# A change to a kernel

A Trainium2 kernel in raw Bass. Each change is traced through the code before it is run; then its result is given, and at the end why.

## The inputs

From the reference program:

~~~python
kernel_name = 'mk_gnn_ffn_d2_gnn_r16_41ebc5'
~~~

The reference program's inputs, by name, type and shape:

~~~text
x: float32 [6250, 256]
src: int32 [100000]
dst: int32 [100000]
edge_weight: float32 [100000]
L0_gnn_weight_l: float32 [256, 256]
L0_gnn_bias_l: float32 [256]
L0_gnn_weight_r: float32 [256, 256]
L0_gnn_bias_r: float32 [256]
L0_ffn_Wr: float32 [256, 8]
L0_ffn_br: float32 [8]
L0_ffn_W1: float32 [8, 256, 256]
L0_ffn_b1: float32 [8, 256]
L0_ffn_g1: float32 [8, 256]
L0_ffn_be1: float32 [8, 256]
L0_ffn_m1: float32 [8, 256]
L0_ffn_v1: float32 [8, 256]
L0_ffn_W2: float32 [8, 256, 256]
L0_ffn_b2: float32 [8, 256]
L0_ffn_g2: float32 [8, 256]
L0_ffn_be2: float32 [8, 256]
L0_ffn_m2: float32 [8, 256]
L0_ffn_v2: float32 [8, 256]
L0_ffn_Wo: float32 [8, 256, 256]
L0_ffn_bo: float32 [8, 256]
L1_gnn_weight: float32 [256, 256]
L1_gnn_bias: float32 [256]
L1_ffn_router_w: float32 [32, 256]
L1_ffn_router_b: float32 [32]
L1_ffn_W1: float32 [32, 256, 64]
L1_ffn_b1: float32 [32, 64]
L1_ffn_W2: float32 [32, 64, 256]
L1_ffn_b2: float32 [32, 256]
~~~

## The kernel

This version passes the check below. Parts that the changes do not touch are left out, as marked.

~~~python
from contextlib import ExitStack, contextmanager
import numpy as np
import concourse.bass as bass
from concourse import mybir
F32 = mybir.dt.float32
F32R = mybir.dt.float32r
BF16 = mybir.dt.bfloat16
I32 = mybir.dt.int32
U32 = mybir.dt.uint32
ALU = mybir.AluOpType
ACT = mybir.ActivationFunctionType
AX = mybir.AxisListType
P = 128
N_NODES = 6250
D = 256
F = D // P
E_EDGES = 100000
EXPERTS0 = 8
EXPERTS1 = 32
HID1 = 64
PAIRS = EXPERTS1 * HID1 // P
GT = 7
# ... lines 23 to 25 left out
W4 = 4 * P
U = 4
TABLES = (U, U)
EDGE_TILES = 784
E_PAD = EDGE_TILES * P
EGROUPS = EDGE_TILES // U
TR = EDGE_TILES // GT
# ... lines 33 to 40 stand in the diff
NG = -(-NTILES // GS)
FAR_BELOW = -1.0e38
# ... lines 43 to 49 stand in the diff
            return ctx.enter_context(nc.sbuf_tensor(name, shape, dt))
        lent = [None]
        def sem(name):
            if lent[0]:
                return lent[0].pop(0)
            return ctx.enter_context(nc.semaphore(name))
# ... lines 56 to 61 left out
        acc_tab = [[nc.dram_tensor(f"acc_tab{i}_{u}", (TABLE_ROWS, D), F32, kind="Internal").ap()
                    for u in range(TABLES[i])] for i in range(2)]
        ident = sb("ident", [P, P])
        lower = sb("lower", [P, P])
        dump_row = sb("dump_row", [P, 1])
        src_f = sb("src_f", [P, EDGE_TILES])
        dst_f = sb("dst_f", [P, EDGE_TILES])
        wgt_f = sb("wgt_f", [P, EDGE_TILES])
        win_i = sb("win_i", [1, EGROUPS], I32)
        rel_f = sb("rel_f", [P, EDGE_TILES])
        iota_w = sb("iota_w", [P, SPAN])
        apart = sb("apart", [1, 1], I32)
        bank = [ctx.enter_context(nc.psum_tensor(f"bank{i}", [P, 512], F32)) for i in range(8)]
        acc = sb("acc", [P, GT, D])
        part = sb("part", [P, GT, D])
        xn = sb("xn", [P, GT, D])
# ... lines 78 to 83 left out
        def wait_apart(eng, semaphore, value):
            eng.wait_ge(semaphore, value)
            eng.sem_inc(s_apart, 1)
        def node_rows(table, g):
            return table[bass.ds(g * (GT * P), GT * P), :].rearrange("(k p) d -> p k d", p=P)
        class LN:
            def __init__(s, n):
# ... lines 91 to 95 left out
                s.xn = sem(f"{n}_xn")
# ... lines 97 to 122 left out
        def ln_normalise(s, acc, xn, tiles):
            for k in tiles:
                nc.vector.tensor_scalar(xn[:, k, :], acc[:, k, :], mv[:, k, 0:1], rstd[:, k:k + 1],
                                        ALU.subtract, ALU.mult).then_inc(s.xn, 1)
        def ln_vector(dve, g, s, acc=acc, xn=xn):
# ... lines 128 to 135 left out
        def ln_transpose(pe, g, s, xn=xn):
# ... lines 137 to 145 left out
        with ExitStack() as c1:
# ... lines 147 to 170 left out
            with ExitStack() as cc, nc.Block() as block:
# ... lines 172 to 175 left out
                xnt = sb1("xnt", [P, F, GT * P])
# ... lines 177 to 181 left out
                iota_i = sb1("iota_i", [P, SPAN], I32)
                rel_n = sb1("rel_n", [P, EDGE_TILES])
                node_i = sb1("node_i", [P, EDGE_TILES], I32)
# ... lines 185 to 191 left out
                def _(pool):
# ... lines 193 to 195 left out
                    nc.gpsimd.affine_select(out=ident[:, :], in_=ident[:, :], compare_op=ALU.not_equal,
                                            fill=1.0, base=0, pattern=[[-1, P]],
                                            channel_multiplier=1).then_inc(s_const, 1)
                    nc.gpsimd.affine_select(out=lower[:, :], in_=lower[:, :], compare_op=ALU.is_gt,
                                            fill=0.0, base=0, pattern=[[-1, P]],
# ... lines 201 to 213 left out
                def _(sp):
                    for n, a in enumerate((src, dst, wgt)):
                        to = erow_i[:, n] if n < 2 else erow_i[:, n].bitcast(F32)
# ... lines 217 to 240 left out
                def _(act):
                    act.wait_ge(s_zero, 1)
                    act.dma_start(acc_tab[0][0][ROWS:TABLE_ROWS, :], zeros[:, 0:D]).then_inc(s_ezero, 16)
                    for u in range(1, TABLES[0]):
                        flat = acc_tab[0][u].rearrange("(p r) d -> p (r d)", p=P)
# ... lines 246 to 271 left out
                def _(pe):
# ... lines 273 to 309 left out
                def _(dve):
# ... lines 311 to 376 left out
        def edge_block(layer, gather_f, scatter_f, scatter_rows):
# ... lines 378 to 388 left out
            with ExitStack() as c2, nc.Block() as block:
# ... lines 390 to 392 left out
                row = [sb2(f"row{b}", [P, U * P], I32) for b in range(2)]
# ... lines 394 to 397 left out
                gidx = [sb2(f"gidx{b}", [P, U], I32) for b in range(2)]
# ... lines 399 to 410 left out
                def _(sp):
                    with sp.If(sp.value_load(apart[:, :], min_val=0, max_val=1) == 1):
                        if layer == 1:
                            sp.wait_ge(s_zero, 1)
                            sp.dma_start(tabs[0][ROWS:TABLE_ROWS, :], zeros[:, 0:D]).then_inc(s_clear, 16)
                            for u in range(1, U):
                                flat = tabs[u].rearrange("(p r) d -> p (r d)", p=P)
# ... lines 418 to 427 left out
                def _(dve):
# ... lines 429 to 463 left out
                def _(pool):
# ... lines 465 to 503 left out
                def _(pe):
# ... lines 505 to 517 left out
                def _(act):
# ... lines 519 to 530 left out
        with borrowed(pair0), ExitStack() as c2, nc.Block() as block:
# ... lines 532 to 665 left out
            def _(act):
# ... lines 667 to 711 left out
        with ExitStack() as c3, nc.Block() as block:
# ... lines 713 to 743 left out
            raw = [raws[:, :, b * D:(b + 1) * D] for b in range(3)]
# ... lines 745 to 781 left out
            def _(sp):
# ... lines 783 to 814 left out
            def _(pool):
# ... lines 816 to 824 left out
            def _(act):
# ... lines 826 to 851 left out
                def group(g, last):
                    def relus(l, j):
                        si, e = STEPS[j]
                        n = SUBS[si][1] * P
                        for m in range(F):
# ... lines 857 to 859 left out
                            nc.scalar.activation(rl[:, l, m, 0:n], bank[2 + 2 * l + m][:, 0:n], ACT.Relu,
                                                 bias=shf[:, l, e, m:m + 1],
# ... lines 862 to 903 left out
            def _(pe):
# ... lines 905 to 993 left out
            def _(dve):
# ... lines 995 to 1060 left out
                def group(g, last):
                    def lower_half(l, j):
                        n = SUBS[STEPS[j][0]][1] * P
                        dve.wait_ge(s_hi[l], g * NS + j + 1)
                        nc.vector.tensor_tensor(hlo[l][j % (2 - l)][:, :, 0:n], rl[:, l, :, 0:n],
                                                hhi[l][j % (2 - l)][:, :, 0:n].bitcast(F32),
                                                ALU.subtract).then_inc(s_lo[l], 1)
# ... lines 1068 to 1078 left out
                    for j in range(NS + 2):
# ... lines 1080 to 1089 left out
                        if not last:
                            if j == AHEAD:
                                dve.wait_ge(ln4.xn, g * GT)
# ... lines 1093 to 1103 left out
                    if not last:
                        dve.wait_ge(ln3.xn, (g + 2) * GT)
                    dve.wait_ge(s_out, g * OUTS + OUTS)
                    dve.wait_ge(s_lo[1], g * NS + NS)
                    ln_vector(dve, g, ln4, acc, xn4)
                    dve.wait_ge(ln4.xn, g * GT + GT)
                    nc.vector.tensor_tensor(acc[:, :, :], acc[:, :, :],
# ... lines 1111 to 1116 left out
                ln_vector(dve, 0, ln3, pre, xn)
# ... lines 1118 to 1124 left out
        with borrowed(pair1), ExitStack() as c4, nc.Block() as block:
            def sb4(name, shape, dt=F32):
                return c4.enter_context(nc.sbuf_tensor(name, shape, dt))
            s_got = [sem(f"n1_got{r}") for r in range(RING)]
            s_gidx = sem("n1_gidx")
# ... lines 1130 to 1142 left out
            s_tr = sem("n1_tr")
            s_xt = sem("n1_xt")
            s_xsplit = sem("n1_xsplit")
            s_log = sem("n1_log")
            s_pick = sem("n1_pick")
            s_oh = sem("n1_oh")
            s_ohtr = sem("n1_ohtr")
            s_oht = sem("n1_oht")
            s_wt = sem("n1_wt")
            s_wup = sem("n1_wup")
            s_wsplit = sem("n1_wsplit")
            s_sel = sem("n1_sel")
            s_selc = sem("n1_selc")
            s_h = sem("n1_h")
            s_r = sem("n1_r")
            s_used = sem("n1_used")
            s_y = sem("n1_y")
# ... lines 1160 to 1207 stand in the diff
            def edges_end(t):
                return min(t * U + U + 1, EGROUPS)
# ... lines 1210 to 1212 left out
            def step_at(s):
                return s - FIRST if 0 <= s - FIRST < NG * PAIRS else None
            def width(g):
                return min(GS, NTILES - g * GS)
            def node_tiles(s):
                t, r = divmod(s, U)
                pairs = ((t - 1, 0), (t, P)) if r == 0 else ((t, 0), (t + 1, P)) if r == U - 1 else ((t, 0),)
                return [(q, at) for q, at in pairs if 0 <= q < NTILES]
            def tile_bank(t):
                return bank[6 + t % 2][:, 0:D]
            def out_tile(k):
                return bank[4 + k // 2][:, (k % 2) * D:(k % 2) * D + D]
            def row(t):
                return rows[:, t % (3 * GS), :]
# ... lines 1227 to 1229 left out
            def _(pool):
                with pool.If(pool.value_load(apart[:, :], min_val=0, max_val=1) == 0):
                    nc.gpsimd.iota(iota_i[:, :], pattern=[[1, 2 * P]], base=0, channel_multiplier=0).then_inc(s_node, 1)
                    first = node_i[:, :].rearrange("p (t j) -> p t j", t=NTILES)
                    nc.gpsimd.iota(first[:, :, 0:REACH], pattern=[[P, NTILES], [0, REACH]], base=-P,
                                   channel_multiplier=0).then_inc(s_node, 1)
                    nc.gpsimd.iota(first[:, :, REACH:], pattern=[[P, NTILES], [0, EDGE_TILES // NTILES - REACH]],
                                   base=0, channel_multiplier=0).then_inc(s_node, 1)
                    pool.wait_ge(s_gidx, 1)
# ... lines 1239 to 1247 stand in the diff
                            wait_apart(pool, s_lo, s - RING + 1)
                        for u in range(U):
                            nc.gpsimd.indirect_dma_start(
                                got[:, s % RING, u, :], None, h_tab[1],
                                bass.IndirectOffsetOnAxis(gidx[:, s * U + u:s * U + u + 1], 0),
                                bounds_check=ROWS - 1, oob_is_err=True).then_inc(s_got[s % RING], 16)
            @block.sync
            def _(sp):
                with sp.If(sp.value_load(apart[:, :], min_val=0, max_val=1) == 0):
                    def tile_rows(table, g):
                        return table[g * W4:g * W4 + width(g) * P, :].rearrange("(k p) d -> p k d", p=P)
                    def group_rows(g):
                        return rows[:, g % 3 * GS:g % 3 * GS + width(g), :]
                    for g in range(NG + 2):
                        if g < NG:
                            if g:
                                wait_apart(sp, s_accin, g * 16)
                            if g >= 3:
# ... lines 1266 to 1279 stand in the diff
                    sp.wait_ge(s_st, 16 * NG)
            @block.scalar
            def _(act):
                with act.If(act.value_load(apart[:, :], min_val=0, max_val=1) == 0):
                    def messages(s):
                        act.wait_ge(s_got[s % RING], (s // RING + 1) * (16 * U))
                        for u in range(U):
                            c = s * U + u
                            last = nc.scalar.activation(got[:, s % RING, u, :], got[:, s % RING, u, :], ACT.Copy,
# ... lines 1289 to 1293 left out
                        nc.scalar.activation(mhi[:, s % 2, :, :], got[:, s % RING, :, :], ACT.Copy).then_inc(s_hi, 1)
                    messages(0)
                    for s in range(SLOTS):
                        if s + 1 < EGROUPS:
                            messages(s + 1)
                        n = step_at(s)
                        if n is not None:
                            g, q = divmod(n, PAIRS)
                            w = width(g) * P
# ... lines 1303 to 1310 stand in the diff
                            nc.scalar.activation(scale[:, t:t + 1], var[:, t:t + 1], ACT.Sqrt).then_inc(s_sd, 1)
                        t = tile_at(s, AT_TURN)
# ... lines 1313 to 1323 stand in the diff
                        t = tile_at(s, AT_MASK)
                        if t is not None:
                            b, at = group_slot(t)
# ... lines 1327 to 1340 stand in the diff
                    def edges(s):
                        for t, at in node_tiles(s):
# ... lines 1343 to 1346 left out
                        for u in range(U):
                            for t, at in node_tiles(s):
                                begins = u == 0 and s == max(t * U - 1, 0)
                                ends = u == U - 1 and s + 1 == edges_end(t)
                                lhs = hot[:, s % 2, u, at:at + P]
# ... lines 1352 to 1354 left out
                    def hidden(n):
                        g, q = divmod(n, PAIRS)
                        w = width(g) * P
                        if q == 0:
# ... lines 1359 to 1365 stand in the diff
                            hi_x, lo_x = xnh[:, g % 2, f, 0:w], xnl[:, g % 2, f, 0:w]
# ... lines 1367 to 1385 stand in the diff
                            edges(s)
                        t = tile_at(s, AT_TURN)
                        if t is not None:
                            pe.wait_ge(s_xn, t + 1)
# ... lines 1390 to 1404 stand in the diff
                        if t is not None:
                            pe.wait_ge(s_oh, t + 1)
                            nc.tensor.transpose(bank[3][0:EXPERTS1, P:2 * P], oh[:, t % 2, :], ident[:, :]).then_inc(s_ohtr, 1)
# ... lines 1408 to 1415 stand in the diff
                            outputs(n)
# ... lines 1417 to 1423 stand in the diff
                    dve.wait_ge(s_node, 5)
                    def messages(s):
# ... lines 1426 to 1429 left out
                                                rel_n[:, s * U:s * U + U].unsqueeze(2).broadcast_to([P, U, n]),
                                                ALU.is_equal).then_inc(s_hot, 1)
# ... lines 1432 to 1437 stand in the diff
                        if n is not None and n % PAIRS == PAIRS - 1:
                            g = n // PAIRS
                            dve.wait_ge(s_used, n + 1)
                            for k in range(width(g)):
                                at = row(g * GS + k)
# ... lines 1443 to 1448 stand in the diff
                            dve.wait_ge(s_accin, t // GS * 16 + 16)
                            nc.vector.tensor_tensor(row(t), tile_bank(t), row(t), ALU.add).then_inc(s_sum, 1)
                            dve.wait_ge(s_sum, t + 1)
                            nc.vector.bn_stats(stats[:, t % 2, :], row(t)).then_inc(s_stats, 1)
                            dve.wait_ge(s_stats, t + 1)
                            nc.vector.bn_aggr(mean[:, t, :], stats[:, t % 2, :]).then_inc(s_aggr, 1)
                            dve.wait_ge(s_aggr, t + 1)
                            nc.vector.tensor_scalar(var[:, t:t + 1], mean[:, t, 1:2], LN_EPS, None, ALU.add).then_inc(s_var, 1)
                        t = tile_at(s, AT_NORM)
                        if t is not None:
# ... lines 1459 to 1465 left out
                            dve.wait_ge(s_newton, t * 5 + 3)
                            nc.vector.tensor_scalar(x, x, -0.5, 1.5, ALU.mult, ALU.add).then_inc(s_newton, 1)
# ... lines 1468 to 1476 stand in the diff
                            b, at = group_slot(t)
# ... lines 1478 to 1493 stand in the diff
                            nc.vector.max(mx[:, :], lg[:, :]).then_inc(s_pick, 1)
# ... lines 1495 to 1499 left out
                            if t >= 2:
# ... lines 1501 to 1512 stand in the diff
        with ExitStack() as c5, nc.Block() as block:
# ... lines 1514 to 1517 left out
            s_wt = sem("m_wt")
            s_sel = sem("m_sel")
            s_selc = sem("m_selc")
            s_log = sem("m_log")
# ... lines 1522 to 1530 left out
            s_r = sem("m_r")
            s_hm = sem("m_hm")
            s_used = sem("m_used")
            s_y = sem("m_y")
            s_st = sem("m_st")
            w1s = sb5("w1s", [P, F, EXPERTS1 * HID1])
            w2s = sb5("w2s", [P, PAIRS, D])
            b1s = sb5("b1s", [P, PAIRS])
            b2s = sb5("b2s", [EXPERTS1, D])
            b2u = sb5("b2u", [EXPERTS1, D])
            rws = sb5("rws", [P, F, EXPERTS1])
            rbs = sb5("rbs", [P, EXPERTS1])
            io_i = sb5("io_i", [P, EXPERTS1], I32)
            io_f = sb5("io_f", [P, EXPERTS1])
            sel_f = sb5("sel_f", [EXPERTS1, PAIRS * P])
            sel = sb5("sel", [EXPERTS1, PAIRS * P], BF16)
            xnt = sb5("xnt5", [P, F, GT * P])
# ... lines 1548 to 1552 left out
            ohT = sb5("ohT", [EXPERTS1, GT * P])
            ohTb = sb5("ohTb", [EXPERTS1, GT * P], BF16)
            hr = sb5("hr", [P, 2, W4])
            hm = [sb5(f"hm{i}", [P, W4]) for i in range(2)]
# ... lines 1557 to 1560 left out
            def _(pool):
                with pool.If(pool.value_load(apart[:, :], min_val=0, max_val=1) == 1):
                    nc.gpsimd.iota(io_i[:, :], pattern=[[1, EXPERTS1]], base=0, channel_multiplier=0).then_inc(s_sel, 1)
                    nc.gpsimd.memset(sel_f[:, :], 0.0).then_inc(s_sel, 1)
                    pool.wait_ge(s_sel, 2)
                    v = sel_f[:, :].rearrange("e (x h) -> e x h", h=HID1)
                    nc.gpsimd.affine_select(out=v, in_=v, compare_op=ALU.not_equal, fill=1.0, base=0,
                                            pattern=[[-1, EXPERTS1], [0, HID1]], channel_multiplier=1).then_inc(s_sel, 1)
            @block.sync
            def _(sp):
                with sp.If(sp.value_load(apart[:, :], min_val=0, max_val=1) == 1):
                    sp.dma_start(w1s[:, :, :], mw1.rearrange("(f p) n -> p f n", p=P)).then_inc(s_wt, 16)
                    sp.dma_start(w2s[:, :, :], mw2.rearrange("(q p) d -> p q d", p=P)).then_inc(s_wt, 16)
                    sp.dma_start(b1s[:, :], mb1).then_inc(s_wt, 16)
                    sp.dma_start(b2s[:, :], mb2).then_inc(s_wt, 16)
                    sp.dma_start(rws[:, :, :], rw.rearrange("(f p) e -> p f e", p=P)).then_inc(s_wt, 16)
                    sp.dma_start(rbs[:, :], rb.partition_broadcast(P)).then_inc(s_wt, 16)
# ... lines 1578 to 1585 left out
            def _(act):
                with act.If(act.value_load(apart[:, :], min_val=0, max_val=1) == 1):
                    act.wait_ge(s_wt, 96)
                    with act.Fori(0, GROUPS) as g:
# ... lines 1590 to 1601 left out
                        for j, (si, q) in enumerate(STEPS5):
# ... lines 1603 to 1606 left out
                            nc.scalar.activation(hr[:, j % 2, 0:n], bank[0 + j % 2][:, 0:n], ACT.Relu,
                                                 bias=b1s[:, q:q + 1]).then_inc(s_r, 1)
            @block.tensor
            def _(pe):
                with pe.If(pe.value_load(apart[:, :], min_val=0, max_val=1) == 1):
                    pe.wait_ge(s_wt, 96)
                    pe.wait_ge(s_selc, 2)
                    with pe.Fori(0, GROUPS) as g:
# ... lines 1615 to 1624 left out
                        for k in range(GT):
# ... lines 1626 to 1628 left out
                            nc.tensor.transpose(bank[k % 2][0:EXPERTS1, 0:P], oh[:, k, :], ident[:, :]).then_inc(s_ohtr, 1)
                        pe.wait_ge(s_oht, g * GT + GT)
                        def hidden(j):
# ... lines 1632 to 1634 left out
                            if j >= 2:
                                pe.wait_ge(s_r, g * NS5 + j - 1)
# ... lines 1637 to 1642 left out
                            nc.tensor.matmul(bank[2 + j % 2][:, 0:n], sel[:, q * P:(q + 1) * P],
                                             ohTb[:, k0 * P:k0 * P + n], start=True, stop=True).then_inc(s_m, 1)
                        def outputs(j):
# ... lines 1646 to 1656 left out
                            last.then_inc(s_used, 1)
# ... lines 1658 to 1663 left out
            def _(dve):
                with dve.If(dve.value_load(apart[:, :], min_val=0, max_val=1) == 1):
                    dve.wait_ge(s_wt, 96)
                    dve.wait_ge(s_sel, 3)
                    nc.vector.tensor_copy(sel[:, :], sel_f[:, :]).then_inc(s_selc, 1)
                    nc.vector.tensor_copy(io_f[:, :], io_i[:, :]).then_inc(s_selc, 1)
                    dve.wait_ge(s_selc, 2)
                    with dve.Fori(0, GROUPS) as g:
                        tables_add(dve, g, tb5, 1)
                        ln_vector(dve, g, ln5)
                        dve.wait_ge(s_log, g + 1)
# ... lines 1675 to 1686 left out
                        for k in range(GT):
                            nc.vector.tensor_scalar(oh[:, k, :], io_f[:, :], mf[:, k:k + 1], None,
                                                    ALU.is_equal).then_inc(s_oh, 1)
                        def finish(si):
                            k0, w = SUBS[si]
                            for k in range(w):
                                if k == 0:
                                    dve.wait_ge(s_used, g * NS5 + PAIRS * (si + 1))
                                nc.vector.scalar_tensor_tensor(yb[:, k0 + k, :], bank[4 + k][:, 0:D], 0.0,
                                                               acc[:, k0 + k, :], ALU.max, ALU.add).then_inc(s_y, 1)
                        dve.wait_ge(s_st, g * 16)
                        for j, (si, q) in enumerate(STEPS5):
# ... lines 1699 to 1701 left out
                            dve.wait_ge(s_r, g * NS5 + j + 1)
                            dve.wait_ge(s_m, g * NS5 + j + 1)
                            if j >= 2:
                                dve.wait_ge(s_used, g * NS5 + j - 1)
                            nc.vector.tensor_tensor(hm[j % 2][:, 0:n], bank[2 + j % 2][:, 0:n], hr[:, j % 2, 0:n],
                                                    ALU.mult).then_inc(s_hm, 1)
                        finish(len(SUBS) - 1)
# ... lines 1709 to 1715 stand in the diff
           L1_gnn_weight, L1_gnn_bias, L1_ffn_router_w, L1_ffn_router_b, L1_ffn_W1, L1_ffn_b1,
           L1_ffn_W2, L1_ffn_b2):
    import concourse.bacc as bacc
    from concourse.bass_utils import run_bass_kernel_spmd
    def padded(a, rows):
        a = np.asarray(a)
        return np.concatenate([a, np.zeros((rows - a.shape[0],) + a.shape[1:], a.dtype)])
    def repeated(a, rows):
        a = np.asarray(a)
        return np.concatenate([a, np.repeat(a[-1:], rows - a.shape[0])])
    def features_first(a):
        return np.asarray(a).reshape(EXPERTS0, F, P).transpose(2, 0, 1)
    arrays = [
        padded(x, ROWS), padded(src, E_PAD), repeated(dst, E_PAD), padded(edge_weight, E_PAD),
        L0_gnn_weight_l, L0_gnn_weight_r, L0_gnn_bias_l, L0_gnn_bias_r, L0_ffn_Wr, L0_ffn_br,
        L0_ffn_W1, *(features_first(a) for a in (L0_ffn_b1, L0_ffn_g1, L0_ffn_be1, L0_ffn_m1, L0_ffn_v1)),
        L0_ffn_W2, *(features_first(a) for a in (L0_ffn_b2, L0_ffn_g2, L0_ffn_be2, L0_ffn_m2, L0_ffn_v2)),
# ... lines 1733 to 1739 stand in the diff
    feeds, args = {}, []
    for name, a in zip(INS, arrays):
        a = np.ascontiguousarray(a)
        feeds[f"in_{name}"] = a
        args.append(nc.dram_tensor(f"in_{name}", a.shape, mybir.dt.from_np(a.dtype), kind="ExternalInput").ap())
# ... lines 1745 to 1748 left out
~~~

## The check

Each version is built for the chip and then run in the instruction-level simulator with its race detector on. The run must end, and the outputs must be finite and agree with the reference within bounds. A version can fail by a data race, a semaphore race, a deadlock, NaN or inf, wrong values, a read of memory that it has not written, or a refusal by the build. The simulator fills memory that was never written with NaN and refuses most reads of bytes that still belong to an earlier tile. The race detector takes semaphore waits and drains, with what follows from them, as order. Queue order serves between TensorE's matmuls and transposes, except in the row-tile case below; on another engine it does not order a compute instruction's write after an earlier compute instruction's read, whatever the distance. It also counts as data races, when nothing orders them, two engines on one PSUM bank and 32-partition quadrant, reads included; two matmuls from different row tiles of one tiling mode into one bank and quadrant; and two Pool instructions in which different Q7 cores both read or both write the same 16 partitions, the cores being counted from each operand's start partition. A wait on an engine's compute instruction covers its earlier compute instructions. Most reads of SBUF or PSUM bytes last written under another tensor's name are refused, padding included.

## Change 1, to the kernel above

~~~diff
--- before.py
+++ after.py
@@ -33,8 +33,10 @@
 SPAN = 64
 REACH = U
 GS = 4
-RING = 6
-WEIGHT_SLOTS = (10, 13, 16)
+RING = 5
+WEIGHT_SLOTS = (8, 10, 12, 14, 16, 18)
+CONST_SLOT = 6
+HI_ROW, LO_ROW = 32, 64
 H_ROWS = ROWS + SPAN
 TABLE_ROWS = ROWS + P
 NTILES = ROWS // P
@@ -43,7 +45,7 @@
 LN_EPS = 1e-5
 BN_EPS = 1e-3
 def build(nc, x, src, dst, wgt, wl, wr, bl, br, gw, gbr, w1, b1, g1, be1, m1, v1,
-          w2, b2, g2, be2, m2, v2, wo, bo, lw, lb, rw, rb, mw1, mb1, mw2, mb2, out):
+          w2, b2, g2, be2, m2, v2, wo, bo, lw, lb, rw, rb, mw1, mb1, mb1r, mw2, mb2, out):
     ctx = ExitStack()
     with ctx:
         def sb(name, shape, dt=F32):
@@ -1160,48 +1162,64 @@
             s_st = sem("n1_st")
             w1h = sb4("n1_w1h", [P, F, EXPERTS1 * HID1], F32R)
             w1l = sb4("n1_w1l", [P, F, EXPERTS1 * HID1], F32R)
-            w2s = sb4("n1_w2s", [P, PAIRS, D])
-            b1s = sb4("n1_b1s", [P, PAIRS])
-            b2s = sb4("n1_b2s", [EXPERTS1, D])
+            w2h = sb4("n1_w2h", [P, PAIRS, D], F32R)
+            w2l = sb4("n1_w2l", [P, PAIRS, D], F32R)
+            b2h = sb4("n1_b2h", [EXPERTS1, D], F32R)
+            b2l = sb4("n1_b2l", [EXPERTS1, D], F32R)
             rws = sb4("n1_rws", [P, F, EXPERTS1])
             rbs = sb4("n1_rbs", [P, EXPERTS1])
             io_i = sb4("n1_io_i", [P, EXPERTS1], I32)
             io_f = sb4("n1_io_f", [P, EXPERTS1])
-            sel_f = sb4("n1_sel_f", [EXPERTS1, PAIRS * P])
-            sel = sb4("n1_sel", [EXPERTS1, PAIRS * P], BF16)
+            stage = sb4("n1_stage", [P, PAIRS * P])
+            sel_f = stage[0:LO_ROW + 1, :]
+            sel = sb4("n1_sel", [LO_ROW + 1, PAIRS * P], F32R)
+            s_b1 = sem("n1_b1")
+            s_fill = sem("n1_fill")
             rows = sb4("n1_rows", [P, 3 * GS, D])
             stats = sb4("n1_stats", [P, 2, 6])
             mean = sb4("n1_mean", [P, NTILES, 2])
             var = sb4("n1_var", [P, NTILES])
             scale = sb4("n1_scale", [P, NTILES])
             nwt = sb4("n1_nwt", [P, NTILES])
-            xnr = sb4("n1_xnr", [P, 2, D])
-            xnt = sb4("n1_xnt", [P, 2, F, P])
+            xnr = sb4("n1_xnr", [P, D])
+            xnt = sb4("n1_xnt", [P, F, P])
             xnh = sb4("n1_xnh", [P, 2, F, W4], F32R)
             xnl = sb4("n1_xnl", [P, 2, F, W4], F32R)
-            ohT = sb4("n1_ohT", [EXPERTS1, 2, W4])
-            ohTb = sb4("n1_ohTb", [EXPERTS1, 2, W4], BF16)
+            ohT = sb4("n1_ohT", [LO_ROW + 1, 2, W4], F32R)
             lg = sb4("n1_lg", [P, EXPERTS1])
             mx = sb4("n1_mx", [P, 8])
             mi = sb4("n1_mi", [P, 8], U32)
             mf = sb4("n1_mf", [P, 1])
             oh = sb4("n1_oh", [P, 2, EXPERTS1])
-            hr = sb4("n1_hr", [P, 2, W4])
-            gidx = sb4("n1_gidx", [P, EDGE_TILES], I32)
-            iota_i = sb4("n1_iota_i", [P, 2 * P], I32)
+            hrh = sb4("n1_hrh", [P, 2, W4], F32R)
+            hrl = sb4("n1_hrl", [P, 2, W4], F32R)
+            s_rl = sem("n1_rl")
+            gidx = src_f[:, :].bitcast(I32)
+            node_i = stage[:, 0:EDGE_TILES].bitcast(I32)
+            iota_i = stage[:, EDGE_TILES:EDGE_TILES + 2 * P].bitcast(I32)
             iota_f = sb4("n1_iota_f", [P, 2 * P])
-            node_i = sb4("n1_node_i", [P, EDGE_TILES], I32)
             rel_n = rel_f
             s_node = sem("n1_node")
             got = sb4("n1_got", [P, RING, U, D])
             mhi = sb4("n1_mhi", [P, 2, U, D], F32R)
             mlo = sb4("n1_mlo", [P, 2, U, D], F32R)
             hot = sb4("n1_hot", [P, 2, U, 2 * P], F32R)
-            PIECES = ((0, GT * P, acc), (GT * P, GT * P, part), (2 * GT * P, EXPERTS1 * HID1 - 2 * GT * P, xn))
-            def raw(i):
-                at, n, buf = PIECES[i]
-                flat = buf[:, :, :].rearrange("p k d -> p (k d)")[:, 0:F * n]
-                return flat.rearrange("p (f n) -> p f n", f=F)
+            CUT = GT * D
+            flat = [a[:, :, :].rearrange("p k d -> p (k d)") for a in (acc, part, xn)]
+            w1_at = (0, CUT // F, 2 * CUT // F, EXPERTS1 * HID1)
+            PIECES = [(w1h[:, :, w1_at[i]:w1_at[i + 1]], w1l[:, :, w1_at[i]:w1_at[i + 1]],
+                       flat[i][:, 0:F * (w1_at[i + 1] - w1_at[i])].rearrange("p (f n) -> p f n", f=F),
+                       mw1.rearrange("(f p) n -> p f n", p=P)[:, :, w1_at[i]:w1_at[i + 1]]) for i in range(3)]
+            w2_rows = ((0, GT), (GT, 2 * GT), (2 * GT, PAIRS))
+            for i, (a, b) in enumerate(w2_rows):
+                at = W4 if i == 2 else 0
+                PIECES.append((w2h[:, a:b, :], w2l[:, a:b, :],
+                               flat[i][:, at:at + (b - a) * D].rearrange("p (q d) -> p q d", d=D),
+                               mw2.rearrange("(q p) d -> p q d", p=P)[:, a:b, :]))
+            LOADED_BEHIND = (0, 0, 0, 1, 2, 0)
+            LOAD_ORDER = (0, 1, 2, 5, 3, 4)
+            fill = flat[2][0:LO_ROW + 1, 2 * W4:3 * W4]
+            b2s = flat[2][0:EXPERTS1, 3 * W4:3 * W4 + D]
             AT_SUM, AT_NORM, AT_TURN, AT_LOG, AT_PICK, AT_MASK, AT_FFN = 1, 2, 3, 4, 5, 6, 7
             FIRST = (GS + 1) * U - U + AT_FFN
             SLOTS = FIRST + NG * PAIRS + 2
@@ -1239,9 +1257,8 @@
                     for s in range(EGROUPS):
                         if s == RING:
                             nc.gpsimd.iota(io_i[:, :], pattern=[[1, EXPERTS1]], base=0, channel_multiplier=0).then_inc(s_sel, 1)
-                            nc.gpsimd.memset(sel_f[:, :], FAR_BELOW).then_inc(s_sel, 1)
-                            pool.wait_ge(s_sel, 2)
-                            v = sel_f[:, :].rearrange("e (x h) -> e x h", h=HID1)
+                            v = sel_f[0:EXPERTS1, :].rearrange("e (x h) -> e x h", h=HID1)
+                            pool.wait_ge(s_fill, 1)
                             nc.gpsimd.affine_select(out=v, in_=v, compare_op=ALU.not_equal, fill=0.0, base=0,
                                                     pattern=[[-1, EXPERTS1], [0, HID1]], channel_multiplier=1).then_inc(s_sel, 1)
                         if s >= RING:
@@ -1266,14 +1283,17 @@
                                 wait_apart(sp, s_st, (g - 2) * 16)
                             sp.dma_start(group_rows(g), tile_rows(acc_tab[1][0], g)).then_inc(s_accin, 16)
                         if g == 0:
-                            for i in range(3):
-                                at, n, _ = PIECES[i]
-                                sp.dma_start(raw(i), mw1.rearrange("(f p) n -> p f n", p=P)[:, :, at:at + n]).then_inc(s_wt, 16)
-                            sp.dma_start(w2s[:, :, :], mw2.rearrange("(q p) d -> p q d", p=P)).then_inc(s_wt, 16)
-                            sp.dma_start(b1s[:, :], mb1).then_inc(s_wt, 16)
+                            for i in LOAD_ORDER[:4]:
+                                sp.dma_start(PIECES[i][2], PIECES[i][3]).then_inc(s_wt, 16)
                             sp.dma_start(b2s[:, :], mb2).then_inc(s_wt, 16)
                             sp.dma_start(rws[:, :, :], rw.rearrange("(f p) e -> p f e", p=P)).then_inc(s_wt, 16)
                             sp.dma_start(rbs[:, :], rb.partition_broadcast(P)).then_inc(s_wt, 16)
+                            wait_apart(sp, s_fill, 1)
+                            for at in (HI_ROW, LO_ROW):
+                                sp.dma_start(sel_f[at:at + 1, :], mb1r).then_inc(s_b1, 16)
+                            for i in LOAD_ORDER[4:]:
+                                wait_apart(sp, s_wsplit, LOADED_BEHIND[i])
+                                sp.dma_start(PIECES[i][2], PIECES[i][3]).then_inc(s_wt, 16)
                         if g >= 2:
                             wait_apart(sp, s_y, min(g * GS - GS, NTILES))
                             sp.dma_start(tile_rows(out, g - 2), group_rows(g - 2)).then_inc(s_st, 16)
@@ -1303,8 +1323,7 @@
                             act.wait_ge(s_h, n + 1)
                             if n >= 2:
                                 act.wait_ge(s_used, n - 1)
-                            nc.scalar.activation(hr[:, n % 2, 0:w], bank[n % 2][:, 0:w], ACT.Relu,
-                                                 bias=b1s[:, q:q + 1]).then_inc(s_r, 1)
+                            nc.scalar.activation(hrh[:, n % 2, 0:w], bank[n % 2][:, 0:w], ACT.Relu).then_inc(s_r, 1)
                         t = tile_at(s, AT_SUM)
                         if t is not None:
                             act.wait_ge(s_var, t + 1)
@@ -1313,11 +1332,10 @@
                         if t is not None:
                             b, at = group_slot(t)
                             act.wait_ge(s_tr, t + 1)
-                            if t >= 2:
-                                act.wait_ge(s_log, t - 1)
-                                act.wait_ge(s_xsplit, t - 1)
+                            act.wait_ge(s_log, t)
+                            act.wait_ge(s_xsplit, t)
                             turned = bank[2][:, 0:D].rearrange("p (f n) -> p f n", f=F)
-                            nc.scalar.activation(xnt[:, t % 2, :, :], turned, ACT.Copy).then_inc(s_xt, 1)
+                            nc.scalar.activation(xnt[:, :, :], turned, ACT.Copy).then_inc(s_xt, 1)
                             if t >= 2 * GS:
                                 act.wait_ge(s_h, (t // GS - 1) * PAIRS)
                             nc.scalar.activation(xnh[:, b, :, at:at + P], turned, ACT.Copy).then_inc(s_xt, 1)
@@ -1327,14 +1345,13 @@
                             act.wait_ge(s_ohtr, t + 1)
                             if t >= 2 * GS:
                                 act.wait_ge(s_h, (t // GS - 1) * PAIRS)
-                            nc.scalar.activation(ohT[:, b, at:at + P], bank[3][0:EXPERTS1, P:2 * P], ACT.Copy)
-                            nc.scalar.activation(ohTb[:, b, at:at + P], bank[3][0:EXPERTS1, P:2 * P],
+                            nc.scalar.activation(ohT[0:EXPERTS1, b, at:at + P], bank[3][0:EXPERTS1, P:2 * P],
                                                  ACT.Copy).then_inc(s_oht, 1)
                         if s in WEIGHT_SLOTS:
                             i = WEIGHT_SLOTS.index(s)
-                            at, n, _ = PIECES[i]
-                            act.wait_ge(s_wt, 128)
-                            nc.scalar.activation(w1h[:, :, at:at + n], raw(i), ACT.Copy).then_inc(s_wup, 1)
+                            act.wait_ge(s_wt, 16 * (7 if i < 4 else i + 4))
+                            upper, _, raw, _ = PIECES[LOAD_ORDER[i]]
+                            nc.scalar.activation(upper, raw, ACT.Copy).then_inc(s_wup, 1)
             @block.tensor
             def _(pe):
                 with pe.If(pe.value_load(apart[:, :], min_val=0, max_val=1) == 0):
@@ -1359,7 +1376,7 @@
                             pe.wait_ge(s_oht, min(g * GS + GS, NTILES))
                             pe.wait_ge(s_xsplit, min(g * GS + GS, NTILES))
                         if n >= 2:
-                            pe.wait_ge(s_r, n - 1)
+                            pe.wait_ge(s_rl, n - 1)
                         to = bank[n % 2][:, 0:w]
                         for f in range(F):
                             hi_w, lo_w = w1h[:, f, q * P:(q + 1) * P], w1l[:, f, q * P:(q + 1) * P]
@@ -1367,19 +1384,27 @@
                             nc.tensor.matmul(to, hi_w, hi_x, start=(f == 0), stop=False)
                             nc.tensor.matmul(to, hi_w, lo_x, start=False, stop=False)
                             nc.tensor.matmul(to, lo_w, hi_x, start=False, stop=False)
-                        nc.tensor.matmul(to, sel[:, q * P:(q + 1) * P], ohTb[:, g % 2, 0:w],
+                        nc.tensor.matmul(to, sel[:, q * P:(q + 1) * P], ohT[:, g % 2, 0:w],
                                          start=False, stop=True).then_inc(s_h, 1)
                     def outputs(n):
                         g, q = divmod(n, PAIRS)
                         if q == 0:
                             pe.wait_ge(s_y, g * GS)
                             for k in range(width(g)):
-                                nc.tensor.matmul(out_tile(k), ohT[:, g % 2, k * P:(k + 1) * P], b2s[:, :],
+                                experts = ohT[0:EXPERTS1, g % 2, k * P:(k + 1) * P]
+                                nc.tensor.matmul(out_tile(k), experts, b2h[:, :],
                                                  start=(k % 2 == 0), stop=False, skip_group_check=True)
-                        pe.wait_ge(s_r, n + 1)
+                                nc.tensor.matmul(out_tile(k), experts, b2l[:, :],
+                                                 start=False, stop=False, skip_group_check=True)
+                        pe.wait_ge(s_rl, n + 1)
                         for k in range(width(g)):
-                            last = nc.tensor.matmul(out_tile(k), hr[:, n % 2, k * P:(k + 1) * P], w2s[:, q, :],
-                                                    start=False, stop=(q == PAIRS - 1), skip_group_check=True)
+                            hi_r, lo_r = hrh[:, n % 2, k * P:(k + 1) * P], hrl[:, n % 2, k * P:(k + 1) * P]
+                            nc.tensor.matmul(out_tile(k), hi_r, w2h[:, q, :], start=False, stop=False,
+                                             skip_group_check=True)
+                            nc.tensor.matmul(out_tile(k), hi_r, w2l[:, q, :], start=False, stop=False,
+                                             skip_group_check=True)
+                            last = nc.tensor.matmul(out_tile(k), lo_r, w2h[:, q, :], start=False,
+                                                    stop=(q == PAIRS - 1), skip_group_check=True)
                         last.then_inc(s_used, 1)
                     for s in range(SLOTS):
                         if s < EGROUPS:
@@ -1390,15 +1415,15 @@
                             pe.wait_ge(s_xt, 2 * t)
                             for f in range(F):
                                 last = nc.tensor.transpose(bank[2][:, f * P:(f + 1) * P],
-                                                           xnr[:, t % 2, f * P:(f + 1) * P], ident[:, :])
+                                                           xnr[:, f * P:(f + 1) * P], ident[:, :])
                             last.then_inc(s_tr, 1)
                         t = tile_at(s, AT_LOG)
                         if t is not None:
-                            pe.wait_ge(s_wt, 128)
+                            pe.wait_ge(s_wt, 112)
                             pe.wait_ge(s_xt, 2 * t + 1)
                             pe.wait_ge(s_oht, t)
                             for f in range(F):
-                                last = nc.tensor.matmul(bank[3][:, 0:EXPERTS1], xnt[:, t % 2, f, :], rws[:, f, :],
+                                last = nc.tensor.matmul(bank[3][:, 0:EXPERTS1], xnt[:, f, :], rws[:, f, :],
                                                         start=(f == 0), stop=(f == F - 1))
                             last.then_inc(s_log, 1)
                         t = tile_at(s, AT_MASK)
@@ -1408,8 +1433,8 @@
                         n = step_at(s)
                         if n is not None:
                             if n == 0:
-                                pe.wait_ge(s_selc, 2)
-                                pe.wait_ge(s_wsplit, 3)
+                                pe.wait_ge(s_selc, 7)
+                                pe.wait_ge(s_wsplit, 6)
                             hidden(n)
                         n = step_at(s - 1)
                         if n is not None:
@@ -1417,7 +1442,7 @@
             @block.vector
             def _(dve):
                 with dve.If(dve.value_load(apart[:, :], min_val=0, max_val=1) == 0):
-                    nc.vector.tensor_copy(gidx[:, :], src_f[:, :]).then_inc(s_gidx, 1)
+                    nc.vector.tensor_copy(gidx, src_f[:, :]).then_inc(s_gidx, 1)
                     dve.wait_ge(s_node, 3)
                     nc.vector.tensor_copy(iota_f[:, :], iota_i[:, :]).then_inc(s_node, 1)
                     nc.vector.tensor_tensor(rel_n[:, :], dst_f[:, :], node_i[:, :], ALU.subtract).then_inc(s_node, 1)
@@ -1432,6 +1457,12 @@
                         dve.wait_ge(s_hi, s + 1)
                         nc.vector.tensor_tensor(mlo[:, s % 2, :, :], got[:, s % RING, :, :],
                                                 mhi[:, s % 2, :, :].bitcast(F32), ALU.subtract).then_inc(s_lo, 1)
+                    nc.vector.memset(sel_f[:, :], 0.0).then_inc(s_selc, 1)
+                    nc.vector.memset(fill[:, :], 0.0).then_inc(s_selc, 1)
+                    dve.wait_ge(s_selc, 2)
+                    nc.vector.memset(sel_f[0:EXPERTS1, :], FAR_BELOW).then_inc(s_fill, 1)
+                    for at in (HI_ROW, LO_ROW):
+                        nc.vector.memset(fill[at:at + 1, :], 1.0).then_inc(s_selc, 1)
                     messages(0)
                     for s in range(SLOTS):
                         n = step_at(s - 2)
@@ -1443,6 +1474,15 @@
                                 nc.vector.scalar_tensor_tensor(at, out_tile(k), 0.0, at, ALU.max, ALU.add).then_inc(s_y, 1)
                         if s + 1 < EGROUPS:
                             messages(s + 1)
+                        n = step_at(s)
+                        if n is not None:
+                            w = width(n // PAIRS) * P
+                            dve.wait_ge(s_r, n + 1)
+                            if n >= 2:
+                                dve.wait_ge(s_used, n - 1)
+                            nc.vector.scalar_tensor_tensor(hrl[:, n % 2, 0:w], bank[n % 2][:, 0:w], 0.0,
+                                                           hrh[:, n % 2, 0:w].bitcast(F32),
+                                                           ALU.max, ALU.subtract).then_inc(s_rl, 1)
                         t = tile_at(s, AT_SUM)
                         if t is not None:
                             dve.wait_ge(s_prod, edges_end(t))
@@ -1468,9 +1508,8 @@
                             dve.wait_ge(s_newton, t * 5 + 4)
                             nc.vector.tensor_tensor(r, r, x, ALU.mult).then_inc(s_newton, 1)
                             dve.wait_ge(s_newton, t * 5 + 5)
-                            if t >= 2:
-                                dve.wait_ge(s_tr, t - 1)
-                            nc.vector.tensor_scalar(xnr[:, t % 2, :], row(t), mean[:, t, 0:1], r,
+                            dve.wait_ge(s_tr, t)
+                            nc.vector.tensor_scalar(xnr[:, :], row(t), mean[:, t, 0:1], r,
                                                     ALU.subtract, ALU.mult).then_inc(s_xn, 1)
                         t = tile_at(s, AT_LOG)
                         if t is not None:
@@ -1478,16 +1517,11 @@
                             dve.wait_ge(s_xt, 2 * t + 2)
                             if t >= 2 * GS:
                                 dve.wait_ge(s_h, (t // GS - 1) * PAIRS)
-                            nc.vector.tensor_tensor(xnl[:, b, :, at:at + P], xnt[:, t % 2, :, :],
+                            nc.vector.tensor_tensor(xnl[:, b, :, at:at + P], xnt[:, :, :],
                                                     xnh[:, b, :, at:at + P].bitcast(F32), ALU.subtract).then_inc(s_xsplit, 1)
                         t = tile_at(s, AT_PICK)
                         if t is not None:
-                            if t == 0:
-                                dve.wait_ge(s_sel, 3)
-                                nc.vector.tensor_copy(sel[:, :], sel_f[:, :]).then_inc(s_selc, 1)
-                                nc.vector.tensor_copy(io_f[:, :], io_i[:, :]).then_inc(s_selc, 1)
-                                dve.wait_ge(s_selc, 2)
-                            dve.wait_ge(s_wt, 128)
+                            dve.wait_ge(s_wt, 112)
                             dve.wait_ge(s_log, t + 1)
                             nc.vector.tensor_tensor(lg[:, :], bank[3][:, 0:EXPERTS1], rbs[:, :], ALU.add).then_inc(s_pick, 1)
                             wait_apart(dve, s_pick, t * 4 + 1)
@@ -1501,12 +1535,27 @@
                                 dve.wait_ge(s_ohtr, t - 1)
                             nc.vector.tensor_scalar(oh[:, t % 2, :], io_f[:, :], mf[:, 0:1], None,
                                                     ALU.is_equal).then_inc(s_oh, 1)
+                        if s == CONST_SLOT:
+                            dve.wait_ge(s_wt, 112)
+                            dve.wait_ge(s_b1, 32)
+                            dve.wait_ge(s_sel, 2)
+                            dve.wait_ge(s_selc, 4)
+                            nc.vector.tensor_copy(sel[:, :], sel_f[:, :]).then_inc(s_selc, 1)
+                            nc.vector.tensor_copy(io_f[:, :], io_i[:, :])
+                            for b in range(2):
+                                nc.vector.tensor_copy(ohT[:, b, :], fill[:, :])
+                            nc.vector.tensor_copy(b2h[:, :], b2s[:, :]).then_inc(s_selc, 1)
+                            dve.wait_ge(s_selc, 6)
+                            nc.vector.tensor_tensor(sel[LO_ROW:LO_ROW + 1, :], sel_f[LO_ROW:LO_ROW + 1, :],
+                                                    sel[LO_ROW:LO_ROW + 1, :].bitcast(F32), ALU.subtract)
+                            nc.vector.tensor_tensor(b2l[:, :], b2s[:, :], b2h[:, :].bitcast(F32),
+                                                    ALU.subtract).then_inc(s_selc, 1)
+                            dve.wait_ge(s_selc, 7)
                         if s in WEIGHT_SLOTS:
                             i = WEIGHT_SLOTS.index(s)
-                            at, n, _ = PIECES[i]
+                            upper, lower_w, raw, _ = PIECES[LOAD_ORDER[i]]
                             dve.wait_ge(s_wup, i + 1)
-                            nc.vector.tensor_tensor(w1l[:, :, at:at + n], raw(i), w1h[:, :, at:at + n].bitcast(F32),
-                                                    ALU.subtract).then_inc(s_wsplit, 1)
+                            nc.vector.tensor_tensor(lower_w, raw, upper.bitcast(F32), ALU.subtract).then_inc(s_wsplit, 1)
         both = borrowed(pair1)
         both.__enter__()
         edge_block(1, src_f, dst_f, dst)
@@ -1709,7 +1758,7 @@
         both.__exit__(None, None, None)
 INS = ["x", "src", "dst", "wgt", "wl", "wr", "bl", "br", "gw", "gbr",
        "w1", "b1", "g1", "be1", "m1", "v1", "w2", "b2", "g2", "be2", "m2", "v2", "wo", "bo",
-       "lw", "lb", "rw", "rb", "mw1", "mb1", "mw2", "mb2"]
+       "lw", "lb", "rw", "rb", "mw1", "mb1", "mb1r", "mw2", "mb2"]
 def kernel(x, src, dst, edge_weight, L0_gnn_weight_l, L0_gnn_bias_l, L0_gnn_weight_r, L0_gnn_bias_r,
            L0_ffn_Wr, L0_ffn_br, L0_ffn_W1, L0_ffn_b1, L0_ffn_g1, L0_ffn_be1, L0_ffn_m1, L0_ffn_v1,
            L0_ffn_W2, L0_ffn_b2, L0_ffn_g2, L0_ffn_be2, L0_ffn_m2, L0_ffn_v2, L0_ffn_Wo, L0_ffn_bo,
@@ -1733,7 +1782,7 @@
         L0_ffn_Wo, L0_ffn_bo, L1_gnn_weight, L1_gnn_bias,
         np.asarray(L1_ffn_router_w).transpose(1, 0), L1_ffn_router_b,
         np.asarray(L1_ffn_W1).transpose(1, 0, 2).reshape(D, EXPERTS1 * HID1),
-        np.asarray(L1_ffn_b1).reshape(PAIRS, P).transpose(1, 0),
+        np.asarray(L1_ffn_b1).reshape(PAIRS, P).transpose(1, 0), np.asarray(L1_ffn_b1).reshape(1, EXPERTS1 * HID1),
         np.asarray(L1_ffn_W2).reshape(EXPERTS1 * HID1, D), L1_ffn_b2,
     ]
     nc = bacc.Bacc("TRN2", target_bir_lowering=False, num_devices=1)
~~~

### Trace

**Step 1. The hunks in order.**
- Constants: `RING` 6 to 5, six `WEIGHT_SLOTS`, `CONST_SLOT = 6`, `HI_ROW, LO_ROW = 32, 64`.
- `build` takes `mb1r`.
- Buffers: w2 and b2 become F32R halves. `stage` holds `sel_f`, `node_i` and `iota_i`, and `gidx` lies on `src_f`. `xnr` and `xnt` become single, `ohT` gets 65 rows, `hrh`/`hrl` appear, and six `PIECES`, `fill` and `b2s` lie over acc, part and xn. New semaphores are `s_b1`, `s_fill`, `s_rl`.
- Pool: the memset goes and `s_fill` is waited.
- SP: seven loads, two bias rows, then two late pieces on `s_wt`.
- ACT: relu without bias, single `xnt`, one `ohT` write, splits by `LOAD_ORDER`.
- PE: bias through `sel`, three products per output, waits on `s_rl`.
- DVE: memsets, the `hrl` step, the constants at slot 6, generic splits.
- Host: `mb1r` as [1, 2048].

**Step 2. Do the carved regions overlap?** CUT = 7*256 = 1792, so `w1_at` = 0, 896, 1792, 2048. Pieces 0 and 1 fill flat[0] and flat[1]. Piece 2 takes 512 words of flat[2] at 0, and piece 5 (rows 14, 15) takes 512:1024. `fill` takes 1024:1536 and `b2s` 1536:1792. Pieces 3 and 4 are 7 rows each, 1792 words, over flat[0] and flat[1]. The regions are disjoint except for the intended reuse.

**Step 3. Is stage rewritten too early?** `node_i` covers words 0:784 and `iota_i` 784:1040. Pool writes both before `s_node` 3, and DVE reads both with increments 4 and 5. `dve.wait_ge(s_node, 5)` precedes the memset of `sel_f`, so its readers have finished. `dve.wait_ge(s_selc, 2)` separates the zero memsets from the FAR_BELOW and 1.0 ones. SP's rows 32 and 64 and Pool's `affine_select` on rows 0:32 both wait for `s_fill` 1, which covers the earlier memset.

**Step 4. The constants at slot 6.** `s_selc` is 2 + 2 = 4 before the slot, 5 after `sel`, 6 after `b2h`, 7 after `b2l`. `s_sel` 2 is the iota plus the affine_select, issued at Pool s = 5 before any ring wait. `s_b1` 32 is the full total of two DMAs. The wait for 6 covers the copies without an increment. The subtraction on row 64 has both SBUF inputs starting at partition 64, so no quadrant rule is touched. PE waits `s_selc` 7. ACT's first `ohT` write follows PE's `s_oh` wait, hence DVE's later pick, hence slot 6. Every row of the 65 is written: rows 33 to 63 by memset through `fill` and `sel_f`.

**Step 5. The hidden pipeline.** For n = 0, PE writes bank 0 and raises `s_h` 1; ACT reads it and raises `s_r` 1; DVE waits `s_r` 1, reads bank 0 and raises `s_rl` 1. Hidden(2) waits `s_rl` 1. For n = 17, DVE waits `s_r` 18 and `s_used` 16, which is outputs(15), the last reader of slot 1. ACT and DVE never read one bank together, since DVE waits for `s_r`. The DVE operation has one PSUM input.

**Step 6. Can the slot order lock?** At slot s, DVE first finishes n-2, then does messages(s+1), whose `s_hi` comes from ACT before its relu. ACT's relu needs hidden(n), whose PE waits reach only DVE work of slot s-1 or messages(s). ACT's `s_var` wait comes after `s_r`, so DVE gets there. At a group boundary, outputs(16) stands in the PE slot after outputs(15), and DVE's additions need only `s_used` 16. No cycle appears.

**Step 7. Single `xnr` and `xnt`.** DVE waits `s_tr` t before rewriting `xnr`. ACT waits `s_log` t and `s_xsplit` t before rewriting `xnt`. PE's logits and DVE's split are exactly its two readers. Tiles come four slots apart, so no stall closes on itself.

**Step 8. `gidx` over `src_f`.** The copy is in place at exactly equal addresses. The later user, `edge_block(1, src_f, ...)`, works under `apart` equal to 1, the opposite branch. `s_gidx` orders the gathers.

**Step 9. Are the reused raw buffers safe to overwrite?** Piece 3 overwrites flat[0] after `s_wsplit` 1. That increment follows DVE's read of piece 0 and, through `s_wup` 1, ACT's read. Piece 4 does the same after `s_wsplit` 2. The write-after-read order holds.

**Step 10. Does each `s_wt` wait name one set of increments?** Four pieces, `b2s`, `rws` and `rbs` give 7*16 = 112. ACT waits 112 at slot 8 before `s_wup` 1, so piece 3 cannot be issued until all seven have landed; 112 is unambiguous. Piece 3 brings the count to 128 and piece 4 to 144. ACT waits `16 * (i + 4)`: 128 at slot 16 and 144 at slot 18.

What makes 128 mean piece 3? SP issues piece 3, then runs `wait_apart(sp, s_wsplit, 2)`, then issues piece 4. `s_wsplit` 2 comes from slot 10 and depends on `s_wup` 2, with `s_wt` at 112 enough. Neither the SP wait nor any instruction before it waits for piece 3 to land. Both DMAs can thus be in flight on one semaphore. Piece 4's sixteen increments, or a mix, can carry 112 to 128 while piece 3 is incomplete. ACT would then read flat[0] for piece 3 with nothing ordering the read behind the DMA.

**Step 11. Could queue order rescue it?** "DMA: Bandwidth & Descriptors" in the Trainium skill says completion is not FIFO per issuing engine and describes this very case of two DMAs sharing a semaphore, where an intermediate wait passes early. The other stream with intermediate waits, `s_accin`, has `wait_apart(sp, s_accin, g * 16)` before every next load. The late pieces lack such a wait on `s_wt`. The suspicion stands.

**Step 12. Remaining places.** `RING` 5 gives matching `s_got[s % RING]` counts of 64 per turn. `experts` and `b2h` are both F32R. The first matmul of each output bank still has start for even k only. Space cannot be totalled from the printed lines.

**Step 13. Weighing.** The arithmetic, the coverage of written bytes and the pipeline hold. The one fault is the wait for `s_wt` 128, which increments of piece 3 or piece 4 can meet. It holds independently of timing in an order-based detector. The forecast is a semaphore race there, with the data race on flat[0] as its consequence.

Verdict before the run: it fails with a semaphore race (chance of passing: 10 in 100).

### Result

The version failed with a semaphore race.

~~~text
SemaphoreRace: Activation (I-10213) waits for semaphore $233 pair1_27 >= 128, which can be met by SP (I-9923) (incremented it to 128) and also by SP (I-9926) (incremented it to 144): on hardware the wait may pass after either.
~~~

## Trying a fix

Steps 10 and 11 found this fault: `s_wt` is $233, Activation's wait for 128 is the split of piece 3, and SP I-9923 and I-9926 are likely the loads of pieces 3 and 4. A repair can hold piece 4 until 128 has arrived.

~~~diff
--- before.py
+++ after.py
@@ -1294,4 +1294,5 @@
                             for i in LOAD_ORDER[4:]:
                                 wait_apart(sp, s_wsplit, LOADED_BEHIND[i])
+                                wait_apart(sp, s_wt, 16 * (i + 4))
                                 sp.dma_start(PIECES[i][2], PIECES[i][3]).then_inc(s_wt, 16)
                         if g >= 2:
~~~

The loop takes i = 3 and then 4, so SP waits for 112 before piece 3 and for 128 before piece 4. Piece 4's increments then come after those that ACT's 128 counts. No deadlock arises, since neither awaited load depends on a later SP instruction. The stream `s_b1` is only awaited at its full total of 32. The remaining risk is a second fault in the large change that this message hid, such as in the shared buffers or a left-out line. Chance of passing: 77 in 100.

The patched version passed the check.

The pass confirms that the split of piece 3 is now ordered behind its load, and that no second fault shows under this check; the patched version was not run on a chip. The patch cures the fault. It gives up the overlap of the two late loads, since SP now waits for piece 3 to land before issuing piece 4. Its wait for 112 before piece 3 adds no order: `s_wsplit` 1 already implies it.

## Why change 1 failed

A wait for an intermediate total names one DMA only if later increments are ordered after that wait or after the increments it counted. The DMA page says that two DMAs in flight on one semaphore can pass such a wait early, with stale data still read. On a chip, not run, ACT could convert part of piece 0's W1 words as W2 weights. Before the change all eight loads were waited at their full total, 128.

The trace in hindsight. The verdict was right, and step 10 decided it: piece 4's only gate was `s_wsplit` 2, which says nothing of piece 3.

Step 11 errs in "The other stream with intermediate waits, `s_accin`". `s_st`, with `wait_apart(sp, s_st, (g - 2) * 16)`, and `s_got`, with `(s // RING + 1) * (16 * U)`, also have them. The finding does not rest on that phrase.

Step 4's placing of slot 6 before the first pick, and step 7's four-slot spacing, rest on `tile_at`, which is not printed. The data race on flat[0] that step 13 names goes with the same repair. The patched version's pass settles the doubts about locking, coverage and space under this check.

To carry over. When further DMAs are added to a semaphore that is waited at intermediate totals, check, for each total waited for, that every DMA whose increments it does not count is ordered after that wait or after the landing of all the DMAs it does count. DMAs that one total counts together may be in flight together. A wait on some other semaphore gives this order only if it follows from that wait or that landing.
